# A change to a kernel

A Trainium2 kernel in Tile for eight cores. Each change is traced through the code before it is run; then its result is given, and at the end why.

## The inputs

From the reference program:

~~~python
kernel_name = 'mk_flamingo_gated_d2_seqx_r4_d7c4d1'
~~~

The reference program's inputs, by name, type and shape, before any split over the cores:

~~~text
x: bfloat16 [4, 1024, 256]
ctx_768: bfloat16 [4, 77, 192]
g_xattn: bfloat16 [2]
g_ffn: bfloat16 [2]
L0_xattn_Wq: bfloat16 [256, 256]
L0_xattn_bq: bfloat16 [256]
L0_xattn_Wk: bfloat16 [192, 256]
L0_xattn_bk: bfloat16 [256]
L0_xattn_Wv: bfloat16 [192, 256]
L0_xattn_bv: bfloat16 [256]
L0_ffn_gate_w: bfloat16 [8, 256]
L0_ffn_w1: bfloat16 [8, 512, 256]
L0_ffn_w2: bfloat16 [8, 256, 512]
L0_ffn_w3: bfloat16 [8, 512, 256]
L1_xattn_Wq: bfloat16 [256, 1024]
L1_xattn_Wk: bfloat16 [192, 1024]
L1_xattn_Wv: bfloat16 [192, 1024]
L1_xattn_Wo: bfloat16 [1024, 256]
L1_xattn_bo: bfloat16 [256]
L1_ffn_gate_w: bfloat16 [8, 256]
L1_ffn_w_gate: bfloat16 [8, 1024, 256]
L1_ffn_w_up: bfloat16 [8, 1024, 256]
L1_ffn_w_down: bfloat16 [8, 256, 1024]
~~~

## The kernel

This version passes the check below. Parts that the changes do not touch are left out, as marked.

~~~python
import numpy as np
from concourse import mybir
from concourse.kernels.custom_comms.operand import DstId, remote_transfer
from concourse.libnrt import PhysicalAddress, get_dma_mask_from_physical, logical_to_physical_core_id
BF = mybir.dt.bfloat16
F32 = mybir.dt.float32
ALU = mybir.AluOpType
ACTF = mybir.ActivationFunctionType
AX = mybir.AxisListType
GROUP = [list(range(8))]
P = 128
NT = 4
D = 256
LK = 77
HEADS = 16
LEVELS = 5
T = 32
EPS = 1e-5
def input_shard_spec():
    b = ("core_a", "core_b")
    return {
        "x": (b, "hbm", None),
        "ctx_768": (b, None, None),
        "L1_ffn_w_gate": ("hbm", None, None),
        "L1_ffn_w_up": ("hbm", None, None),
        "L1_ffn_w_down": ("hbm", None, None),
    }
def _route(arm, rank):
    lg = arm.logical
    src = logical_to_physical_core_id(lg, arm.node_id_4, trn_type="TRN2")
    dst = logical_to_physical_core_id(lg - lg % 8 + rank, arm.node_id_4, trn_type="TRN2")
    pa = PhysicalAddress.from_phys(dst)
    mask = get_dma_mask_from_physical(src, dst)
    return DstId(rid=pa.rid, pnc=pa.pnc), [e for e in range(16) if mask >> e & 1]
def _mask(engines):
    return sum(1 << e for e in engines)
def kernel(tc, ins, outs):
    nc = tc.nc
    V, A, G, PE = nc.vector, nc.scalar, nc.gpsimd, nc.tensor
    def full(k):
        t = ins[k]
        return t[tuple(slice(None) for _ in t.shape)]
# ... lines 43 to 50 left out
    ):
        def psA():
            return pa_pool.tile([P, 2, 512], F32, name="psa")
        def psB(dtype=F32):
            return pb_pool.tile([P, 512 if dtype == F32 else 1024], dtype, name="psb", tag="psb")
        xb = ap.tile([P, NT, D], BF, name="xb")
        nc.sync.dma_start(out=xb[:], in_=full("x").flatten_outer_dims().rearrange("(n p) d -> p n d", p=P))
        ctx = ap.tile([LK, 192], BF, name="ctx")
        A.dma_start(out=ctx[:], in_=full("ctx_768").flatten_outer_dims())
        def load_c(k, n, eng):
            t = wp.tile([P, 2, n], BF, name=k)
            eng.dma_start(out=t[:, 0, :], in_=ins[k][0:128, :])
            eng.dma_start(out=t[:64, 1, :], in_=ins[k][128:192, :])
            return t
        wk0 = load_c("L0_xattn_Wk", 256, A)
        bqk = cp.tile([P, 2, 2], BF, name="bqk")
# ... lines 67 to 69 left out
        wq0T = wp.tile([P, 2, D], BF, name="wq0T")
        nc.sync.dma_start_transpose(out=wq0T[:], in_=full("L0_xattn_Wq"))
        xT = ap.tile([P, 2, 512], BF, name="xT")
        nc.sync.dma_start_transpose(out=xT[:], in_=full("x").flatten_outer_dims())
        wv0 = load_c("L0_xattn_Wv", 256, A)
        bv = cp.tile([1, D], BF, name="bv")
        G.dma_start(out=bv[:], in_=full("L0_xattn_bv").unsqueeze(0))
        gin = cp.tile([P, 4], BF, name="gin")
        G.dma_start(out=gin[:, 0:2], in_=full("g_xattn").partition_broadcast(P))
        G.dma_start(out=gin[:, 2:4], in_=full("g_ffn").partition_broadcast(P))
        gws = cp.tile([8, 2, D], BF, name="gws")
        G.dma_start(out=gws[:, 0, :], in_=full("L0_ffn_gate_w"))
        G.dma_start(out=gws[:, 1, :], in_=full("L1_ffn_gate_w"))
        bo = cp.tile([1, D], BF, name="bo")
        G.dma_start(out=bo[:], in_=full("L1_xattn_bo").unsqueeze(0))
        def wbuf(shape, name):
            return bp.tile(shape, BF, name=name, tag="wbuf")
        w1T, w3T, w2T = [], [], []
        for e in range(8):
            if e % 2 == 0:
                a1 = wbuf([P, 2, 2, 512], f"w1T{e}")
                a3 = wbuf([P, 2, 2, 512], f"w3T{e}")
                a2 = wbuf([P, 2, 4, D], f"w2T{e}")
# ... lines 93 to 95 left out
            nc.sync.dma_start_transpose(out=w1T[e], in_=ins["L0_ffn_w1"][e])
            nc.sync.dma_start_transpose(out=w3T[e], in_=ins["L0_ffn_w3"][e])
            nc.sync.dma_start_transpose(out=w2T[e], in_=ins["L0_ffn_w2"][e])
        wk1 = load_c("L1_xattn_Wk", 1024, nc.sync)
        wv1 = load_c("L1_xattn_Wv", 1024, nc.sync)
        wq1T = wp.tile([P, 8, D], BF, name="wq1T")
        nc.sync.dma_start_transpose(out=wq1T[:], in_=full("L1_xattn_Wq"))
        wo1 = wp.tile([P, 8, D], BF, name="wo1")
        nc.sync.dma_start(out=wo1[:], in_=full("L1_xattn_Wo").rearrange("(t p) d -> p t d", p=P))
        wgT = [wbuf([P, 2, 1024], f"wgT{e}") for e in range(4)]
        wuT = [wbuf([P, 2, 1024], f"wuT{e}") for e in range(4)]
        wdT = [wbuf([P, 8, D], f"wdT{e}") for e in range(4)]
        for e in range(4):
# ... lines 109 to 111 left out
        identf = cp.tile([P, P], F32, name="identf")
        G.memset(identf[:], 0.0)
        G.affine_select(out=identf[:], in_=identf[:], compare_op=ALU.not_equal, fill=1.0,
                        base=0, pattern=[[-1, P]], channel_multiplier=1)
        ident = cp.tile([P, P], BF, name="ident")
        V.tensor_copy(out=ident[:], in_=identf[:])
        ones = cp.tile([P, P], BF, name="ones")
        V.memset(ones[:], 1.0)
        onesm = cp.tile([P, P], F32, name="onesm")
        V.memset(onesm[:], 1.0 / D)
        tri = cp.tile([P, P], BF, name="tri")
        G.affine_select(out=tri[:], in_=ones[:], compare_op=ALU.is_gt, fill=0.0,
                        base=0, pattern=[[1, P]], channel_multiplier=-1)
        iota256 = cp.tile([P, D], F32, name="iota256")
        G.iota(iota256[:], pattern=[[1, D]], base=0, channel_multiplier=0, allow_small_or_imprecise_dtypes=True)
        iob = cp.tile([P, D], BF, name="iob")
        V.tensor_copy(out=iob[:], in_=iota256[:])
        mhalf = cp.tile([P, NT], F32, name="mhalf")
        V.memset(mhalf[:], -0.5)
        tg = cp.tile([P, 4], F32, name="tg")
        A.activation(out=tg[:], in_=gin[:], func=ACTF.Tanh)
        def rstd_of(mv):
            ve = kp.tile([P, NT], F32, name="ve")
            G.tensor_scalar(out=ve[:], in0=mv[:, :, 1], scalar1=EPS, scalar2=None, op0=ALU.add)
            rs = kp.tile([P, NT], F32, name="rstd")
            G.tensor_tensor(out=rs[:], in0=ve[:], in1=mhalf[:], op=ALU.pow)
            return rs
        def stats(src):
            st = kp.tile([P, NT, 6], F32, name="bnst")
            mv = kp.tile([P, NT, 2], F32, name="bnmv")
            for i in range(NT):
                V.bn_stats(out=st[:, i, :], in_=src[:, i, :])
                V.bn_aggr(out=mv[:, i, :], in_=st[:, i, :])
            return mv, rstd_of(mv)
        ctxT = ap.tile([P, 2, LK], BF, name="ctxT")
        pt = psB(BF)
        PE.transpose(out=pt[:, 0:LK], in_=ctx[:, 0:128], identity=ident[:LK, :LK])
        PE.transpose(out=pt[:64, 128:128 + LK], in_=ctx[:, 128:192], identity=ident[:LK, :LK])
        V.tensor_copy(out=ctxT[:, 0, :], in_=pt[:, 0:LK])
        V.tensor_copy(out=ctxT[:64, 1, :], in_=pt[:64, 128:128 + LK])
        CK = ((0, 128), (1, 64))
# ... lines 153 to 157 left out
        kf = ap.tile([P, 2, LK], F32, name="kf")
        khl = ap.tile([P, 2, 2, LK], BF, name="khl")
# ... lines 160 to 162 left out
        V.tensor_copy(out=khl[:, 0], in_=kf[:])
        V.tensor_tensor(out=khl[:, 1], in0=kf[:], in1=khl[:, 0], op=ALU.subtract)
        bqr = ap.tile([P, 2, P], BF, name="bqr")
# ... lines 166 to 173 left out
        bbc = ap.tile([P, LK], F32, name="bbc")
        V.tensor_copy(out=bbc[:], in_=pb[:, 0:LK])
# ... lines 176 to 183 left out
        Af = ap.tile([P, 2, LK], F32, name="Af")
        V.tensor_copy(out=Af[:], in_=pA[:, 0:256].rearrange("p (t k) -> p t k", t=2)[:, :, 0:LK])
# ... lines 186 to 188 left out
        Ac = ap.tile([P, 2, LK], F32, name="Ac")
        V.tensor_tensor(out=Ac[:], in0=Af[:], in1=pm[:, 0:LK].unsqueeze(1).to_broadcast([P, 2, LK]), op=ALU.subtract)
        Ahl = ap.tile([P, 2, 2, LK], BF, name="Ahl")
        V.tensor_copy(out=Ahl[:, 0], in_=Ac[:])
        V.tensor_tensor(out=Ahl[:, 1], in0=Ac[:], in1=Ahl[:, 0], op=ALU.subtract)
# ... lines 194 to 197 left out
        vf = ap.tile([LK, D], F32, name="vf")
        A.copy(out=vf[:], in_=pv[:LK, 0:D])
        _, rstd0 = stats(xb)
        pS = psB()
        for i in range(NT):
            n = 0
# ... lines 204 to 208 left out
        lg = ap.tile([P, NT, LK], F32, name="lg")
# ... lines 210 to 212 left out
        nmx = kp.tile([P, NT], F32, name="nmx")
        V.tensor_reduce(out=nmx[:], in_=lg[:], axis=AX.X, op=ALU.max, negate=True)
        ex = ap.tile([P, NT, LK], F32, name="ex")
        sm = kp.tile([P, NT], F32, name="sm")
        for i in range(NT):
            A.activation(out=ex[:, i, :], in_=lg[:, i, :], func=ACTF.Exp, bias=nmx[:, i:i + 1], accum_out=sm[:, i:i + 1])
        rs = kp.tile([P, NT], F32, name="rs")
        V.reciprocal(out=rs[:], in_=sm[:])
        V.tensor_scalar(out=rs[:], in0=rs[:], scalar1=tg[:, 0:1], scalar2=None, op0=ALU.mult)
        pe_ = psB()
        for i in range(NT):
            PE.transpose(out=pe_[:LK, i * 128:(i + 1) * 128], in_=ex[:, i, :], identity=identf[:])
        eT = ap.tile([LK, 512], F32, name="eT")
        V.tensor_copy(out=eT[:], in_=pe_[:LK, :])
        acc = ap.tile([P, NT, D], F32, name="acc")
        for j in range(2):
            po = psB()
            for i in (2 * j, 2 * j + 1):
                o = po[:, (i % 2) * D:(i % 2 + 1) * D]
                PE.matmul(o, lhsT=eT[:, i * 128:(i + 1) * 128], rhs=vf[:], start=True, stop=True)
                V.scalar_tensor_tensor(out=acc[:, i, :], in0=o, scalar=rs[:, i:i + 1], in1=xb[:, i, :],
                                       op0=ALU.mult, op1=ALU.add)
        gwT = cp.tile([P, 2, 2, 8], F32, name="gwT")
        pt = psB(BF)
        for l in range(2):
            for dt in range(2):
                PE.transpose(out=pt[:, (l * 2 + dt) * 8:(l * 2 + dt + 1) * 8], in_=gws[:, l, dt * 128:(dt + 1) * 128],
                             identity=ident[:8, :8])
        V.tensor_copy(out=gwT[:].rearrange("p l t e -> p (l t e)"), in_=pt[:, 0:32])
        def normalize(mv, rstd, src, dst, dst_b=None):
            for i in range(NT):
                V.tensor_scalar(out=dst[:, i, :], in0=src[:, i, :], scalar1=mv[:, i, 0:1], scalar2=rstd[:, i:i + 1],
                                op0=ALU.subtract, op1=ALU.mult)
                if dst_b is not None:
                    A.copy(out=dst_b[:, i, :], in_=dst[:, i, :])
        def transpose_f32(src, dst_b, dst_f):
            for i in range(NT):
                p = psB()
                for dt in range(2):
                    PE.transpose(out=p[:, dt * 128:(dt + 1) * 128], in_=src[:, i, dt * 128:(dt + 1) * 128],
                                 identity=identf[:])
                pr = p[:, 0:256].rearrange("p (t k) -> p t k", t=2)
                if dst_b is not None:
                    A.copy(out=dst_b[:, :, i * 128:(i + 1) * 128], in_=pr)
                if dst_f is not None:
                    V.tensor_copy(out=dst_f[:, :, i * 128:(i + 1) * 128], in_=pr)
        def gate_logits(xnTf, l):
            p = psB()
            for i in range(NT):
                for dt in range(2):
                    PE.matmul(p[:, i * 8:(i + 1) * 8], lhsT=xnTf[:, dt, i * 128:(i + 1) * 128], rhs=gwT[:, l, dt, :],
                              start=dt == 0, stop=dt == 1)
            return p
        xn = ap.tile([P, NT, D], F32, name="xn", tag="f4", bufs=3)
        xnTf = ap.tile([P, 2, 512], F32, name="xnTf", tag="f4", bufs=3)
        xnT = ap.tile([P, 2, 512], BF, name="xnT")
# ... lines 269 to 272 left out
        gl = ap.tile([P, NT, 8], F32, name="gl")
        V.tensor_copy(out=gl[:].rearrange("p n e -> p (n e)"), in_=pg[:, 0:32])
        m8 = ap.tile([P, NT, 8], F32, name="m8")
        i8 = ap.tile([P, NT, 8], mybir.dt.uint32, name="i8")
# ... lines 277 to 279 left out
        i8f = ap.tile([P, NT, 2], F32, name="i8f")
        V.tensor_copy(out=i8f[:], in_=i8[:, :, 0:2])
        d12 = kp.tile([P, NT], F32, name="d12")
        V.tensor_tensor(out=d12[:], in0=m8[:, :, 1], in1=m8[:, :, 0], op=ALU.subtract)
        e12 = kp.tile([P, NT], F32, name="e12")
        A.activation(out=e12[:], in_=d12[:], func=ACTF.Exp)
        den = kp.tile([P, NT], F32, name="den")
        V.tensor_scalar(out=den[:], in0=e12[:], scalar1=1.0, scalar2=None, op0=ALU.add)
        wt = ap.tile([P, 2, NT], F32, name="wt")
        V.reciprocal(out=wt[:, 0, :], in_=den[:])
        V.tensor_scalar(out=wt[:, 0, :], in0=wt[:, 0, :], scalar1=tg[:, 2:3], scalar2=None, op0=ALU.mult)
        V.tensor_tensor(out=wt[:, 1, :], in0=wt[:, 0, :], in1=e12[:], op=ALU.mult)
        io8 = iota256[:, 0:8].unsqueeze(1).to_broadcast([P, NT, 8])
        wg = ap.tile([P, NT, 8], F32, name="wg")
        oh = [kp.tile([P, NT, 8], F32, name=f"oh{k}") for k in range(2)]
# ... lines 295 to 297 left out
        V.tensor_tensor(out=wg[:], in0=oh[0][:], in1=oh[1][:], op=ALU.add)
        for e in range(8):
            h = kp.tile([P, 4, 512], BF, name="h0", tag="t4", bufs=4)
            for f in range(4):
# ... lines 302 to 308 left out
                s = kp.tile([P, 512], BF, name="s0")
                A.activation(out=s[:], in_=pp[:, 0, :], func=ACTF.Silu)
                V.tensor_tensor(out=h[:, f, :], in0=pp[:, 1, :], in1=s[:], op=ALU.mult)
            for j in range(2):
                po = psB()
                for i in (2 * j, 2 * j + 1):
                    o = po[:, (i % 2) * D:(i % 2 + 1) * D]
                    for f in range(4):
                        PE.matmul(o, lhsT=h[:, f, i * 128:(i + 1) * 128], rhs=w2T[e][:, f, :], start=f == 0, stop=f == 3)
                    V.scalar_tensor_tensor(out=acc[:, i, :], in0=o, scalar=wg[:, i, e:e + 1], in1=acc[:, i, :],
                                           op0=ALU.mult, op1=ALU.add)
        kT1 = ap.tile([P, 8, LK], BF, name="kT1")
        vT1 = ap.tile([P, 8, LK], BF, name="vT1")
        for wsrc, dst in ((wk1, kT1), (wv1, vT1)):
            for q in range(2):
                p = psB()
                for t in range(4):
                    it = q * 4 + t
                    for c, n in CK:
                        PE.matmul(p[:, t * 128:t * 128 + LK], lhsT=wsrc[:n, c, it * 128:(it + 1) * 128], rhs=ctxT[:n, c, :],
                                  start=c == 0, stop=c == 1)
                A.copy(out=dst[:, q * 4:(q + 1) * 4, :], in_=p[:].rearrange("p (t k) -> p t k", t=4)[:, :, 0:LK])
        A1 = ap.tile([P, 2, HEADS, LK], BF, name="A1")
        for dt in range(2):
            for q in range(4):
                for par in range(2):
                    p = psB()
                    for t in range(2):
                        hh = q * 4 + t * 2 + par
                        lo = par * 64
                        PE.matmul(p[:, t * 128:t * 128 + LK], lhsT=wq1T[lo:lo + 64, hh // 2, dt * 128:(dt + 1) * 128],
                                  rhs=kT1[lo:lo + 64, hh // 2, :], start=True, stop=True)
                    A.mul(out=A1[:, dt, :, :].rearrange("p (q t r) k -> p q r t k", q=4, t=2)[:, q, par],
                          in_=p[:, 0:256].rearrange("p (t k) -> p t k", t=2)[:, :, 0:LK], mul=0.125)
        vo_d = nc.dram_tensor("vo_scratch", [HEADS, LK, D], BF)
        vo77 = [wbuf([LK, 8, D], f"vo77{u}") for u in range(2)]
        for q in range(4):
            for par in range(2):
                p = psB()
                for t in range(2):
                    hh = q * 4 + t * 2 + par
                    lo = par * 64
                    PE.matmul(p[:LK, t * D:(t + 1) * D], lhsT=vT1[lo:lo + 64, hh // 2, :], rhs=wo1[lo:lo + 64, hh // 2, :],
                              start=True, stop=True)
                A.copy(out=vo77[q // 2][:].rearrange("k (q t r) d -> k q r t d", q=2, t=2)[:, q % 2, par],
                       in_=p[:LK, :].rearrange("p (t d) -> p t d", t=2))
        for u in range(2):
            A.dma_start(out=vo_d[u * 8:(u + 1) * 8, :, :].rearrange("h k d -> k h d"), in_=vo77[u][:])
        JT = 10
        JL = HEADS * LK - 9 * 128
        vo = ap.tile([P, JT, D], BF, name="vo")
        vflat = vo_d[:, :, :].rearrange("h k d -> (h k) d")
        A.dma_start(out=vo[:, 0:9, :], in_=vflat[0:1152, :].rearrange("(t p) d -> p t d", p=P))
        A.dma_start(out=vo[:JL, 9, :], in_=vflat[1152:1232, :])
        mv, rstd = stats(acc)
        xn2 = ap.tile([P, NT, D], BF, name="xn2")
        normalize(mv, rstd, acc, xn2)
        xn2T = ap.tile([P, 2, 512], BF, name="xn2T")
# ... lines 367 to 372 left out
        for i in range(NT):
            at = kp.tile([P, HEADS, LK], BF, name="at")
            for u in range(2):
# ... lines 376 to 382 left out
                mx = kp.tile([P, 8], F32, name="mx")
                V.tensor_reduce(out=mx[:].rearrange("p (b h) -> p b h", b=2), in_=sv, axis=AX.X, op=ALU.max)
                df = kp.tile([P, 8, LK], F32, name="df")
# ... lines 386 to 388 left out
                ee = kp.tile([P, 8, LK], BF, name="ee")
                A.activation(out=ee[:], in_=df[:], func=ACTF.Exp)
                s1 = kp.tile([P, 8], F32, name="s1")
# ... lines 392 to 396 left out
            aT = kp.tile([P, JT, P], BF, name="aT")
# ... lines 398 to 417 left out
        xn3 = ap.tile([P, NT, D], F32, name="xn3", tag="f4", bufs=3)
        xn3b = ap.tile([P, NT, D], BF, name="xn3b")
        normalize(mv, rstd, acc, xn3, xn3b)
        xn3T = ap.tile([P, 2, 512], F32, name="xn3T", tag="f4", bufs=3)
# ... lines 422 to 424 left out
        mx = kp.tile([P, NT], F32, name="mx1")
        V.tensor_reduce(out=mx[:], in_=pgv, axis=AX.X, op=ALU.max)
        ge = ap.tile([P, NT, 8], F32, name="ge")
        V.tensor_tensor(out=ge[:], in0=pgv, in1=mx[:].unsqueeze(2).to_broadcast([P, NT, 8]), op=ALU.subtract)
        A.activation(out=ge[:], in_=ge[:], func=ACTF.Exp)
        sm = kp.tile([P, NT], F32, name="sm1")
        V.tensor_reduce(out=sm[:], in_=ge[:], axis=AX.X, op=ALU.add)
        V.reciprocal(out=sm[:], in_=sm[:])
        aff = ap.tile([P, 2, NT, 4], F32, name="aff")
        V.tensor_tensor(out=aff[:], in0=ge[:].rearrange("p n (g e) -> p g n e", g=2),
                        in1=sm[:].unsqueeze(1).unsqueeze(3).to_broadcast([P, 2, NT, 4]), op=ALU.mult)
        xg = ap.tile([P, 2, NT, D], BF, name="xg")
        ag = ap.tile([P, 2, NT, 4], F32, name="ag")
        ysum = ap.tile([P, 2, NT, D], BF, name="ysum")
        every = [wbuf([P, 2, NT, D], f"every{k}") for k in range(4)]
        for t in every:
            G.memset(t[:].rearrange("p r n d -> p (r n d)").bitcast(F32), 0.0)
        cc_cm = tc.collective(replica_groups=GROUP, shared_outs=[xg[:], ag[:], ysum[:]] + [t[:] for t in every], sems=4)
        cc = cc_cm.__enter__()
        for arm in tc.SwitchCoreId([mybir.EngineType.Pool], n=512):
            r = arm.logical % 8
            tr = []
            for q in (0, 1):
                dst, en = _route(arm, (r & 6) | q)
                mine = en[q * 8:q * 8 + 8]
                tr.append(remote_transfer(dst_ids=[dst], dma_engine_mask=_mask(mine), remote_sem=cc.sems[0].sem,
                                          src=aff[:, q], dst=ag[:, r & 1]))
            cc.remote_dma_fused(tr)
            tr = []
            for q in (0, 1):
                dst, en = _route(arm, (r & 6) | q)
                mine = en[q * 8:q * 8 + 8]
                tr.append(remote_transfer(dst_ids=[dst], dma_engine_mask=_mask(mine), remote_sem=cc.sems[1].sem,
                                          src=xn3b[:], dst=xg[:, r & 1]))
            cc.remote_dma_fused(tr)
        cc.wait_inc(cc.sems[0], 16, acquire=[ag[:]])
        cc.wait_inc(cc.sems[1], 16, acquire=[xg[:]])
        a = ag[:].rearrange("p g n e -> p (g n) e")
        step = 1.0 / T
        thr = ap.tile([P, 4, T], F32, name="thr")
        iot = iota256[:, 0:T].unsqueeze(1).to_broadcast([P, 4, T])
        V.tensor_scalar(out=thr[:], in0=iot, scalar1=step, scalar2=None, op0=ALU.mult)
        lo = ap.tile([P, 4], F32, name="lo")
        V.memset(lo[:], 0.0)
        for lv in range(LEVELS):
            mk = kp.tile([P, 8, 4, T], BF, name="mk")
            for t in range(8):
                V.tensor_tensor(out=mk[:, t], in0=a[:, t, :].unsqueeze(2).to_broadcast([P, 4, T]), in1=thr[:], op=ALU.is_ge)
            pc = psB()
            for t in range(8):
                PE.matmul(pc[:, 0:4 * T], lhsT=ones[:], rhs=mk[:, t].rearrange("p e t -> p (e t)"), start=t == 0, stop=t == 7)
            gk = kp.tile([P, 4, T], F32, name="gk")
            V.tensor_scalar(out=gk[:].rearrange("p e t -> p (e t)"), in0=pc[:, 0:4 * T], scalar1=255.5, scalar2=step,
                            op0=ALU.is_ge, op1=ALU.mult)
            nn = kp.tile([P, 4], F32, name="nn")
            V.tensor_reduce(out=nn[:], in_=gk[:], axis=AX.X, op=ALU.add)
            V.scalar_tensor_tensor(out=lo[:], in0=nn[:], scalar=-step, in1=lo[:], op0=ALU.add, op1=ALU.add)
            if lv < LEVELS - 1:
                step = step / T
                V.scalar_tensor_tensor(out=thr[:], in0=iot, scalar=step, in1=lo[:].unsqueeze(2).to_broadcast([P, 4, T]),
                                       op0=ALU.mult, op1=ALU.add)
        hi = kp.tile([P, 4], F32, name="hi")
        V.tensor_scalar(out=hi[:], in0=lo[:], scalar1=step, scalar2=None, op0=ALU.add)
        m2 = ap.tile([P, 8, 2, 4], BF, name="m2")
        V.tensor_tensor(out=m2[:, :, 0, :], in0=a, in1=hi[:].unsqueeze(1).to_broadcast([P, 8, 4]), op=ALU.is_ge)
        ge_lo = kp.tile([P, 8, 4], BF, name="ge_lo")
        V.tensor_tensor(out=ge_lo[:], in0=a, in1=lo[:].unsqueeze(1).to_broadcast([P, 8, 4]), op=ALU.is_ge)
        V.tensor_tensor(out=m2[:, :, 1, :], in0=ge_lo[:], in1=m2[:, :, 0, :], op=ALU.subtract)
        m2f = m2[:].rearrange("p t k e -> p (t k e)")
        pp_ = psB()
        PE.matmul(pp_[:, 0:64], lhsT=tri[:], rhs=m2f, start=True, stop=False)
        for s in range(1, 8):
            PE.matmul(pp_[:, s * 8:64], lhsT=ones[:], rhs=m2f[:, 0:64 - s * 8], start=False, stop=s == 7)
        pn = psB()
        for t in range(8):
            PE.matmul(pn[:, 0:8], lhsT=ones[:], rhs=m2f[:, t * 8:(t + 1) * 8], start=t == 0, stop=t == 7)
        cgt = kp.tile([P, 4], F32, name="cgt")
        V.tensor_copy(out=cgt[:], in_=pn[:, 0:4])
        ppv = pp_[:, 0:64].rearrange("p (t k e) -> p t k e", t=8, k=2)
        pe1 = kp.tile([P, 8, 4], F32, name="pe1")
        V.tensor_tensor(out=pe1[:], in0=ppv[:, :, 1, :], in1=cgt[:].unsqueeze(1).to_broadcast([P, 8, 4]), op=ALU.add)
        V.tensor_tensor(out=pe1[:], in0=pe1[:], in1=m2[:, :, 1, :], op=ALU.mult)
        pg1 = kp.tile([P, 8, 4], F32, name="pg1")
        V.tensor_tensor(out=pg1[:], in0=ppv[:, :, 0, :], in1=m2[:, :, 0, :], op=ALU.mult)
        V.tensor_tensor(out=pe1[:], in0=pe1[:], in1=pg1[:], op=ALU.add)
        un = kp.tile([P, 8, 4], F32, name="un")
        V.tensor_scalar(out=un[:], in0=ge_lo[:], scalar1=-4096.0, scalar2=4096.0, op0=ALU.mult, op1=ALU.add)
        pos = ap.tile([P, 8, 4], F32, name="pos")
        V.tensor_tensor(out=pos[:], in0=pe1[:], in1=un[:], op=ALU.add)
        ab = ap.tile([P, 8, 4], BF, name="ab")
        V.tensor_copy(out=ab[:], in_=a)
        xgt = xg[:].rearrange("p g n d -> p (g n) d")
        PT = [wbuf([P, 2, 8, P], f"PT{e}") for e in range(4)]
        xe = ap.tile([P, 4, 2, D], BF, name="xe")
        for e in range(4):
            Pm = kp.tile([P, 8, D], BF, name="Pm", tag="t4", bufs=4)
# ... lines 521 to 523 left out
            for dt in range(2):
                for t in range(8):
                    PE.matmul(px[:, dt * D:(dt + 1) * D], lhsT=xgt[:, t, dt * 128:(dt + 1) * 128], rhs=Pm[:, t, :],
                              start=t == 0, stop=t == 7)
            xi = kp.tile([P, 2, D], BF, name="xi")
# ... lines 529 to 534 left out
            gsl = kp.tile([P, 2], F32, name="gsl")
# ... lines 536 to 542 left out
            h = kp.tile([P, 8, D], BF, name="h1", tag="t4", bufs=4)
            for ip in range(4):
# ... lines 545 to 551 left out
                s_ = kp.tile([P, 512], BF, name="s1t")
# ... lines 553 to 556 left out
            for rh in range(2):
                for i in range(8):
                    PE.matmul(pd[:, rh * D:(rh + 1) * D], lhsT=h[:, i, rh * 128:(rh + 1) * 128], rhs=wdT[e][:, i, :],
                              start=i == 0, stop=i == 7)
                V.tensor_scalar(out=xe[:, e, rh, :], in0=pd[:, rh * D:(rh + 1) * D], scalar1=gsl[:, rh:rh + 1], scalar2=None,
                                op0=ALU.mult)
        yt = ap.tile([P, 8, D], BF, name="yt", tag="f4", bufs=3)
        for t in range(8):
            py = psB()
            n = 0
            for e in range(4):
                for rh in range(2):
                    PE.matmul(py[:, 0:D], lhsT=PT[e][:, rh, t, :], rhs=xe[:, e, rh, :], start=n == 0, stop=n == 7)
                    n += 1
            A.copy(out=yt[:, t, :], in_=py[:, 0:D])
        for arm in tc.SwitchCoreId([mybir.EngineType.Pool], n=512):
            r = arm.logical % 8
            tr = []
            for q in (0, 1):
                dst, en = _route(arm, (r & 6) | q)
                mine = en[q * 8:q * 8 + 8]
                tr.append(remote_transfer(dst_ids=[dst], dma_engine_mask=_mask(mine), remote_sem=cc.sems[2].sem,
                                          src=yt[:, q * 4:(q + 1) * 4, :], dst=ysum[:, r & 1]))
            cc.remote_dma_fused(tr)
        cc.wait_inc(cc.sems[2], 16, acquire=[ysum[:]])
        fin = ap.tile([P, NT, D], BF, name="fin")
        for i in range(NT):
            yy = kp.tile([P, D], BF, name="yy")
            V.tensor_tensor(out=yy[:], in0=ysum[:, 0, i, :], in1=ysum[:, 1, i, :], op=ALU.add)
            V.scalar_tensor_tensor(out=fin[:, i, :], in0=yy[:], scalar=tg[:, 3:4], in1=acc[:, i, :], op0=ALU.mult, op1=ALU.add)
        for arm in tc.SwitchCoreId([mybir.EngineType.Pool], n=512):
            r = arm.logical % 8
            dst, en = _route(arm, 0)
            cc.remote_dma_fused([remote_transfer(dst_ids=[dst], dma_engine_mask=_mask(en[:8]), remote_sem=cc.sems[3].sem,
                                                 src=fin[:], dst=every[r // 2][:, r % 2])])
            if r == 0:
                cc.wait_inc(cc.sems[3], 64, acquire=[t[:] for t in every])
        cc_cm.__exit__(None, None, None)
        of = outs[0][:, :, :].flatten_outer_dims().rearrange("(r n p) d -> p r n d", p=P, n=NT)
        for r in range(8):
            nc.sync.dma_start(out=of[:, r], in_=every[r // 2][:, r % 2])
~~~

## The check

Each version is built for the chip and then run in the instruction-level simulator with its race detector on. The run must end, and the outputs must be finite and agree with the reference within bounds. A version can fail by a data race, a semaphore race, a deadlock, NaN or inf, wrong values, a read of memory that it has not written, or a refusal by the build. The simulator fills memory that was never written with NaN and refuses most reads of bytes that still belong to an earlier tile. Tile gives a tile its slot at its first write; tiles of one tag take their slots in the order in which the code first writes them, while other ready work may be reordered; a deadlock over slots is found when the kernel is built.

## Change 1, to the kernel above

~~~diff
--- before.py
+++ after.py
@@ -84,6 +84,12 @@
         G.dma_start(out=bo[:], in_=full("L1_xattn_bo").unsqueeze(0))
         def wbuf(shape, name):
             return bp.tile(shape, BF, name=name, tag="wbuf")
+        wk1 = load_c("L1_xattn_Wk", 1024, nc.sync)
+        wv1 = load_c("L1_xattn_Wv", 1024, nc.sync)
+        wq1T = wp.tile([P, 8, D], BF, name="wq1T")
+        nc.sync.dma_start_transpose(out=wq1T[:], in_=full("L1_xattn_Wq"))
+        wo1 = wp.tile([P, 8, D], BF, name="wo1")
+        nc.sync.dma_start(out=wo1[:], in_=full("L1_xattn_Wo").rearrange("(t p) d -> p t d", p=P))
         w1T, w3T, w2T = [], [], []
         for e in range(8):
             if e % 2 == 0:
@@ -96,12 +102,6 @@
             nc.sync.dma_start_transpose(out=w1T[e], in_=ins["L0_ffn_w1"][e])
             nc.sync.dma_start_transpose(out=w3T[e], in_=ins["L0_ffn_w3"][e])
             nc.sync.dma_start_transpose(out=w2T[e], in_=ins["L0_ffn_w2"][e])
-        wk1 = load_c("L1_xattn_Wk", 1024, nc.sync)
-        wv1 = load_c("L1_xattn_Wv", 1024, nc.sync)
-        wq1T = wp.tile([P, 8, D], BF, name="wq1T")
-        nc.sync.dma_start_transpose(out=wq1T[:], in_=full("L1_xattn_Wq"))
-        wo1 = wp.tile([P, 8, D], BF, name="wo1")
-        nc.sync.dma_start(out=wo1[:], in_=full("L1_xattn_Wo").rearrange("(t p) d -> p t d", p=P))
         wgT = [wbuf([P, 2, 1024], f"wgT{e}") for e in range(4)]
         wuT = [wbuf([P, 2, 1024], f"wuT{e}") for e in range(4)]
         wdT = [wbuf([P, 8, D], f"wdT{e}") for e in range(4)]
@@ -126,6 +126,23 @@
         G.iota(iota256[:], pattern=[[1, D]], base=0, channel_multiplier=0, allow_small_or_imprecise_dtypes=True)
         iob = cp.tile([P, D], BF, name="iob")
         V.tensor_copy(out=iob[:], in_=iota256[:])
+        jcol = cp.tile([P, 1], F32, name="jcol")
+        pcol = cp.tile([P, 1], F32, name="pcol")
+        G.iota(pcol[:], pattern=[[0, 1]], base=0, channel_multiplier=1, allow_small_or_imprecise_dtypes=True)
+        sel4 = cp.tile([P, 4], F32, name="sel4")
+        G.memset(sel4[:], 0.0)
+        G.affine_select(out=sel4[:], in_=sel4[:], compare_op=ALU.not_equal, fill=1.0,
+                        base=0, pattern=[[-T, 4]], channel_multiplier=1)
+        blk = cp.tile([P, P], BF, name="blk")
+        G.memset(blk[:], 0.0)
+        jg = cp.tile([P, 1], F32, name="jg")
+        V.memset(jg[:], 0.0)
+        for g in range(4):
+            V.memset(blk[g * T:(g + 1) * T, g * T:(g + 1) * T], 1.0)
+            V.memset(jg[g * T:(g + 1) * T, :], float(g * T))
+        V.tensor_tensor(out=jcol[:], in0=pcol[:], in1=jg[:], op=ALU.subtract)
+        onef = cp.tile([P, P], F32, name="onef")
+        V.memset(onef[:], 1.0)
         mhalf = cp.tile([P, NT], F32, name="mhalf")
         V.memset(mhalf[:], -0.5)
         tg = cp.tile([P, 4], F32, name="tg")
@@ -197,6 +214,13 @@
         PE.matmul(pv[:LK, 0:D], lhsT=ones[0:1, 0:LK], rhs=bv[0:1, :], start=False, stop=True)
         vf = ap.tile([LK, D], F32, name="vf")
         A.copy(out=vf[:], in_=pv[:LK, 0:D])
+        gwT = cp.tile([P, 2, 2, 8], F32, name="gwT")
+        pt = psB(BF)
+        for l in range(2):
+            for dt in range(2):
+                PE.transpose(out=pt[:, (l * 2 + dt) * 8:(l * 2 + dt + 1) * 8], in_=gws[:, l, dt * 128:(dt + 1) * 128],
+                             identity=ident[:8, :8])
+        V.tensor_copy(out=gwT[:].rearrange("p l t e -> p (l t e)"), in_=pt[:, 0:32])
         _, rstd0 = stats(xb)
         pS = psB()
         for i in range(NT):
@@ -216,6 +240,17 @@
         sm = kp.tile([P, NT], F32, name="sm")
         for i in range(NT):
             A.activation(out=ex[:, i, :], in_=lg[:, i, :], func=ACTF.Exp, bias=nmx[:, i:i + 1], accum_out=sm[:, i:i + 1])
+        kT1 = ap.tile([P, 8, LK], BF, name="kT1")
+        vT1 = ap.tile([P, 8, LK], BF, name="vT1")
+        for wsrc, dst in ((wk1, kT1), (wv1, vT1)):
+            for q in range(2):
+                p = psB()
+                for t in range(4):
+                    it = q * 4 + t
+                    for c, n in CK:
+                        PE.matmul(p[:, t * 128:t * 128 + LK], lhsT=wsrc[:n, c, it * 128:(it + 1) * 128], rhs=ctxT[:n, c, :],
+                                  start=c == 0, stop=c == 1)
+                A.copy(out=dst[:, q * 4:(q + 1) * 4, :], in_=p[:].rearrange("p (t k) -> p t k", t=4)[:, :, 0:LK])
         rs = kp.tile([P, NT], F32, name="rs")
         V.reciprocal(out=rs[:], in_=sm[:])
         V.tensor_scalar(out=rs[:], in0=rs[:], scalar1=tg[:, 0:1], scalar2=None, op0=ALU.mult)
@@ -232,13 +267,6 @@
                 PE.matmul(o, lhsT=eT[:, i * 128:(i + 1) * 128], rhs=vf[:], start=True, stop=True)
                 V.scalar_tensor_tensor(out=acc[:, i, :], in0=o, scalar=rs[:, i:i + 1], in1=xb[:, i, :],
                                        op0=ALU.mult, op1=ALU.add)
-        gwT = cp.tile([P, 2, 2, 8], F32, name="gwT")
-        pt = psB(BF)
-        for l in range(2):
-            for dt in range(2):
-                PE.transpose(out=pt[:, (l * 2 + dt) * 8:(l * 2 + dt + 1) * 8], in_=gws[:, l, dt * 128:(dt + 1) * 128],
-                             identity=ident[:8, :8])
-        V.tensor_copy(out=gwT[:].rearrange("p l t e -> p (l t e)"), in_=pt[:, 0:32])
         def normalize(mv, rstd, src, dst, dst_b=None):
             for i in range(NT):
                 V.tensor_scalar(out=dst[:, i, :], in0=src[:, i, :], scalar1=mv[:, i, 0:1], scalar2=rstd[:, i:i + 1],
@@ -263,6 +291,38 @@
                     PE.matmul(p[:, i * 8:(i + 1) * 8], lhsT=xnTf[:, dt, i * 128:(i + 1) * 128], rhs=gwT[:, l, dt, :],
                               start=dt == 0, stop=dt == 1)
             return p
+        A1 = ap.tile([P, 2, HEADS, LK], BF, name="A1")
+        for dt in range(2):
+            for q in range(4):
+                for par in range(2):
+                    p = psB()
+                    for t in range(2):
+                        hh = q * 4 + t * 2 + par
+                        lo = par * 64
+                        PE.matmul(p[:, t * 128:t * 128 + LK], lhsT=wq1T[lo:lo + 64, hh // 2, dt * 128:(dt + 1) * 128],
+                                  rhs=kT1[lo:lo + 64, hh // 2, :], start=True, stop=True)
+                    A.mul(out=A1[:, dt, :, :].rearrange("p (q t r) k -> p q r t k", q=4, t=2)[:, q, par],
+                          in_=p[:, 0:256].rearrange("p (t k) -> p t k", t=2)[:, :, 0:LK], mul=0.125)
+        vo_d = nc.dram_tensor("vo_scratch", [HEADS, LK, D], BF)
+        vo77 = [wbuf([LK, 8, D], f"vo77{u}") for u in range(2)]
+        for q in range(4):
+            for par in range(2):
+                p = psB()
+                for t in range(2):
+                    hh = q * 4 + t * 2 + par
+                    lo = par * 64
+                    PE.matmul(p[:LK, t * D:(t + 1) * D], lhsT=vT1[lo:lo + 64, hh // 2, :], rhs=wo1[lo:lo + 64, hh // 2, :],
+                              start=True, stop=True)
+                A.copy(out=vo77[q // 2][:].rearrange("k (q t r) d -> k q r t d", q=2, t=2)[:, q % 2, par],
+                       in_=p[:LK, :].rearrange("p (t d) -> p t d", t=2))
+        for u in range(2):
+            A.dma_start(out=vo_d[u * 8:(u + 1) * 8, :, :].rearrange("h k d -> k h d"), in_=vo77[u][:])
+        JT = 10
+        JL = HEADS * LK - 9 * 128
+        vo = ap.tile([P, JT, D], BF, name="vo")
+        vflat = vo_d[:, :, :].rearrange("h k d -> (h k) d")
+        A.dma_start(out=vo[:, 0:9, :], in_=vflat[0:1152, :].rearrange("(t p) d -> p t d", p=P))
+        A.dma_start(out=vo[:JL, 9, :], in_=vflat[1152:1232, :])
         xn = ap.tile([P, NT, D], F32, name="xn", tag="f4", bufs=3)
         xnTf = ap.tile([P, 2, 512], F32, name="xnTf", tag="f4", bufs=3)
         xnT = ap.tile([P, 2, 512], BF, name="xnT")
@@ -317,49 +377,6 @@
                         PE.matmul(o, lhsT=h[:, f, i * 128:(i + 1) * 128], rhs=w2T[e][:, f, :], start=f == 0, stop=f == 3)
                     V.scalar_tensor_tensor(out=acc[:, i, :], in0=o, scalar=wg[:, i, e:e + 1], in1=acc[:, i, :],
                                            op0=ALU.mult, op1=ALU.add)
-        kT1 = ap.tile([P, 8, LK], BF, name="kT1")
-        vT1 = ap.tile([P, 8, LK], BF, name="vT1")
-        for wsrc, dst in ((wk1, kT1), (wv1, vT1)):
-            for q in range(2):
-                p = psB()
-                for t in range(4):
-                    it = q * 4 + t
-                    for c, n in CK:
-                        PE.matmul(p[:, t * 128:t * 128 + LK], lhsT=wsrc[:n, c, it * 128:(it + 1) * 128], rhs=ctxT[:n, c, :],
-                                  start=c == 0, stop=c == 1)
-                A.copy(out=dst[:, q * 4:(q + 1) * 4, :], in_=p[:].rearrange("p (t k) -> p t k", t=4)[:, :, 0:LK])
-        A1 = ap.tile([P, 2, HEADS, LK], BF, name="A1")
-        for dt in range(2):
-            for q in range(4):
-                for par in range(2):
-                    p = psB()
-                    for t in range(2):
-                        hh = q * 4 + t * 2 + par
-                        lo = par * 64
-                        PE.matmul(p[:, t * 128:t * 128 + LK], lhsT=wq1T[lo:lo + 64, hh // 2, dt * 128:(dt + 1) * 128],
-                                  rhs=kT1[lo:lo + 64, hh // 2, :], start=True, stop=True)
-                    A.mul(out=A1[:, dt, :, :].rearrange("p (q t r) k -> p q r t k", q=4, t=2)[:, q, par],
-                          in_=p[:, 0:256].rearrange("p (t k) -> p t k", t=2)[:, :, 0:LK], mul=0.125)
-        vo_d = nc.dram_tensor("vo_scratch", [HEADS, LK, D], BF)
-        vo77 = [wbuf([LK, 8, D], f"vo77{u}") for u in range(2)]
-        for q in range(4):
-            for par in range(2):
-                p = psB()
-                for t in range(2):
-                    hh = q * 4 + t * 2 + par
-                    lo = par * 64
-                    PE.matmul(p[:LK, t * D:(t + 1) * D], lhsT=vT1[lo:lo + 64, hh // 2, :], rhs=wo1[lo:lo + 64, hh // 2, :],
-                              start=True, stop=True)
-                A.copy(out=vo77[q // 2][:].rearrange("k (q t r) d -> k q r t d", q=2, t=2)[:, q % 2, par],
-                       in_=p[:LK, :].rearrange("p (t d) -> p t d", t=2))
-        for u in range(2):
-            A.dma_start(out=vo_d[u * 8:(u + 1) * 8, :, :].rearrange("h k d -> k h d"), in_=vo77[u][:])
-        JT = 10
-        JL = HEADS * LK - 9 * 128
-        vo = ap.tile([P, JT, D], BF, name="vo")
-        vflat = vo_d[:, :, :].rearrange("h k d -> (h k) d")
-        A.dma_start(out=vo[:, 0:9, :], in_=vflat[0:1152, :].rearrange("(t p) d -> p t d", p=P))
-        A.dma_start(out=vo[:JL, 9, :], in_=vflat[1152:1232, :])
         mv, rstd = stats(acc)
         xn2 = ap.tile([P, NT, D], BF, name="xn2")
         normalize(mv, rstd, acc, xn2)
@@ -433,68 +450,91 @@
         aff = ap.tile([P, 2, NT, 4], F32, name="aff")
         V.tensor_tensor(out=aff[:], in0=ge[:].rearrange("p n (g e) -> p g n e", g=2),
                         in1=sm[:].unsqueeze(1).unsqueeze(3).to_broadcast([P, 2, NT, 4]), op=ALU.mult)
-        xg = ap.tile([P, 2, NT, D], BF, name="xg")
-        ag = ap.tile([P, 2, NT, 4], F32, name="ag")
-        ysum = ap.tile([P, 2, NT, D], BF, name="ysum")
         every = [wbuf([P, 2, NT, D], f"every{k}") for k in range(4)]
         for t in every:
             G.memset(t[:].rearrange("p r n d -> p (r n d)").bitcast(F32), 0.0)
-        cc_cm = tc.collective(replica_groups=GROUP, shared_outs=[xg[:], ag[:], ysum[:]] + [t[:] for t in every], sems=4)
+        xgp = ap.tile([P, NT, D], BF, name="xgp")
+        agp = ap.tile([P, NT, 4], F32, name="agp")
+        ysum = ap.tile([P, NT, D], BF, name="ysum")
+        par = cp.tile([P, 2], F32, name="par")
+        cc_cm = tc.collective(replica_groups=GROUP, shared_outs=[xgp[:], agp[:], ysum[:]] + [t[:] for t in every], sems=6)
         cc = cc_cm.__enter__()
         for arm in tc.SwitchCoreId([mybir.EngineType.Pool], n=512):
             r = arm.logical % 8
-            tr = []
-            for q in (0, 1):
-                dst, en = _route(arm, (r & 6) | q)
-                mine = en[q * 8:q * 8 + 8]
-                tr.append(remote_transfer(dst_ids=[dst], dma_engine_mask=_mask(mine), remote_sem=cc.sems[0].sem,
-                                          src=aff[:, q], dst=ag[:, r & 1]))
-            cc.remote_dma_fused(tr)
-            tr = []
-            for q in (0, 1):
-                dst, en = _route(arm, (r & 6) | q)
-                mine = en[q * 8:q * 8 + 8]
-                tr.append(remote_transfer(dst_ids=[dst], dma_engine_mask=_mask(mine), remote_sem=cc.sems[1].sem,
-                                          src=xn3b[:], dst=xg[:, r & 1]))
-            cc.remote_dma_fused(tr)
-        cc.wait_inc(cc.sems[0], 16, acquire=[ag[:]])
-        cc.wait_inc(cc.sems[1], 16, acquire=[xg[:]])
-        a = ag[:].rearrange("p g n e -> p (g n) e")
+            dst, en = _route(arm, r ^ 1)
+            cc.remote_dma_fused([remote_transfer(dst_ids=[dst], dma_engine_mask=_mask(en), remote_sem=cc.sems[0].sem,
+                                                 src=aff[:, 1 - (r & 1)], dst=agp[:])])
+            cc.remote_dma_fused([remote_transfer(dst_ids=[dst], dma_engine_mask=_mask(en), remote_sem=cc.sems[1].sem,
+                                                 src=xn3b[:], dst=xgp[:])])
+            G.memset(par[:, 0:1], float(r & 1))
+            G.memset(par[:, 1:2], float(1 - (r & 1)))
+        a = ap.tile([P, 8, 4], F32, name="a")
+        own = kp.tile([P, NT, 4], F32, name="own")
+        V.tensor_scalar(out=own[:], in0=aff[:, 0], scalar1=par[:, 1:2], scalar2=None, op0=ALU.mult)
+        V.scalar_tensor_tensor(out=a[:, 0:4, :], in0=aff[:, 1], scalar=par[:, 0:1], in1=own[:], op0=ALU.mult, op1=ALU.add)
+        qm = ap.tile([P, 2, P], BF, name="qm")
+        for k in range(2):
+            V.tensor_scalar(out=qm[:, k, :], in0=ones[:], scalar1=par[:, k:k + 1], scalar2=None, op0=ALU.mult)
+        cc.wait_inc(cc.sems[0], 16, acquire=[agp[:]])
+        V.tensor_copy(out=a[:, 4:8, :], in_=agp[:])
+        ar = ap.tile([P, 8, P], F32, name="ar")
+        prow = psA()
+        for t in range(8):
+            PE.matmul(prow[:, t // 4, (t % 4) * 128:(t % 4 + 1) * 128],
+                      lhsT=a[:, t, :].unsqueeze(2).to_broadcast([P, 4, T]), rhs=identf[:], start=True, stop=True)
+            if t % 4 == 3:
+                eng = A.copy if t == 3 else V.tensor_copy
+                eng(out=ar[:, t - 3:t + 1, :].rearrange("p t k -> p (t k)"), in_=prow[:, t // 4, :])
+        arf = ar[:].rearrange("p t k -> p (t k)")
         step = 1.0 / T
-        thr = ap.tile([P, 4, T], F32, name="thr")
-        iot = iota256[:, 0:T].unsqueeze(1).to_broadcast([P, 4, T])
-        V.tensor_scalar(out=thr[:], in0=iot, scalar1=step, scalar2=None, op0=ALU.mult)
-        lo = ap.tile([P, 4], F32, name="lo")
-        V.memset(lo[:], 0.0)
+        thr = kp.tile([P, 1], F32, name="thr")
+        V.tensor_scalar(out=thr[:], in0=jcol[:], scalar1=step, scalar2=None, op0=ALU.mult)
+        lo1 = kp.tile([P, 1], F32, name="lo1")
+        V.memset(lo1[:], 0.0)
+        junk = ap.tile([P, 1024], BF, name="junk")
         for lv in range(LEVELS):
-            mk = kp.tile([P, 8, 4, T], BF, name="mk")
-            for t in range(8):
-                V.tensor_tensor(out=mk[:, t], in0=a[:, t, :].unsqueeze(2).to_broadcast([P, 4, T]), in1=thr[:], op=ALU.is_ge)
+            cnt = kp.tile([P, 1], F32, name="cnt")
+            V.tensor_scalar(out=junk[:], in0=arf, scalar1=thr[:], scalar2=None, op0=ALU.is_ge, op1=ALU.add, accum_out=cnt[:])
+            gk = kp.tile([P, 1], BF, name="gk")
+            V.tensor_scalar(out=gk[:], in0=cnt[:], scalar1=255.5, scalar2=step, op0=ALU.is_ge, op1=ALU.mult)
             pc = psB()
-            for t in range(8):
-                PE.matmul(pc[:, 0:4 * T], lhsT=ones[:], rhs=mk[:, t].rearrange("p e t -> p (e t)"), start=t == 0, stop=t == 7)
-            gk = kp.tile([P, 4, T], F32, name="gk")
-            V.tensor_scalar(out=gk[:].rearrange("p e t -> p (e t)"), in0=pc[:, 0:4 * T], scalar1=255.5, scalar2=step,
-                            op0=ALU.is_ge, op1=ALU.mult)
-            nn = kp.tile([P, 4], F32, name="nn")
-            V.tensor_reduce(out=nn[:], in_=gk[:], axis=AX.X, op=ALU.add)
-            V.scalar_tensor_tensor(out=lo[:], in0=nn[:], scalar=-step, in1=lo[:], op0=ALU.add, op1=ALU.add)
+            PE.matmul(pc[:, 0:1], lhsT=blk[:], rhs=gk[:], start=True, stop=True)
+            base = kp.tile([P, 1], F32, name="base")
+            V.tensor_scalar(out=base[:], in0=lo1[:], scalar1=-step, scalar2=None, op0=ALU.add)
+            lo2 = kp.tile([P, 1], F32, name="lo2")
+            if lv < LEVELS - 1:
+                nb = kp.tile([P, 1], F32, name="nb")
+                V.scalar_tensor_tensor(out=nb[:], in0=jcol[:], scalar=step / T, in1=base[:], op0=ALU.mult, op1=ALU.add)
+                thr = kp.tile([P, 1], F32, name="thr")
+                V.tensor_tensor(out=thr[:], in0=pc[:, 0:1], in1=nb[:], op=ALU.add)
+            V.tensor_tensor(out=lo2[:], in0=pc[:, 0:1], in1=base[:], op=ALU.add)
+            lo1 = lo2
             if lv < LEVELS - 1:
                 step = step / T
-                V.scalar_tensor_tensor(out=thr[:], in0=iot, scalar=step, in1=lo[:].unsqueeze(2).to_broadcast([P, 4, T]),
-                                       op0=ALU.mult, op1=ALU.add)
-        hi = kp.tile([P, 4], F32, name="hi")
-        V.tensor_scalar(out=hi[:], in0=lo[:], scalar1=step, scalar2=None, op0=ALU.add)
+        lsel = kp.tile([P, 2, 4], F32, name="lsel")
+        V.tensor_scalar(out=lsel[:, 0, :], in0=sel4[:], scalar1=lo1[:], scalar2=None, op0=ALU.mult)
+        V.scalar_tensor_tensor(out=lsel[:, 1, :], in0=sel4[:], scalar=step, in1=lsel[:, 0, :], op0=ALU.mult, op1=ALU.add)
+        plo = psB()
+        PE.matmul(plo[:, 0:8], lhsT=onef[:], rhs=lsel[:].rearrange("p k e -> p (k e)"), start=True, stop=True)
+        lohi = kp.tile([P, 2, 4], F32, name="lohi")
+        V.tensor_copy(out=lohi[:].rearrange("p k e -> p (k e)"), in_=plo[:, 0:8])
+        lo, hi = lohi[:, 0, :], lohi[:, 1, :]
         m2 = ap.tile([P, 8, 2, 4], BF, name="m2")
-        V.tensor_tensor(out=m2[:, :, 0, :], in0=a, in1=hi[:].unsqueeze(1).to_broadcast([P, 8, 4]), op=ALU.is_ge)
+        V.tensor_tensor(out=m2[:, :, 0, :], in0=a[:], in1=hi.unsqueeze(1).to_broadcast([P, 8, 4]), op=ALU.is_ge)
         ge_lo = kp.tile([P, 8, 4], BF, name="ge_lo")
-        V.tensor_tensor(out=ge_lo[:], in0=a, in1=lo[:].unsqueeze(1).to_broadcast([P, 8, 4]), op=ALU.is_ge)
+        V.tensor_tensor(out=ge_lo[:], in0=a[:], in1=lo.unsqueeze(1).to_broadcast([P, 8, 4]), op=ALU.is_ge)
         V.tensor_tensor(out=m2[:, :, 1, :], in0=ge_lo[:], in1=m2[:, :, 0, :], op=ALU.subtract)
         m2f = m2[:].rearrange("p t k e -> p (t k e)")
         pp_ = psB()
         PE.matmul(pp_[:, 0:64], lhsT=tri[:], rhs=m2f, start=True, stop=False)
-        for s in range(1, 8):
-            PE.matmul(pp_[:, s * 8:64], lhsT=ones[:], rhs=m2f[:, 0:64 - s * 8], start=False, stop=s == 7)
+        for s in range(1, 4):
+            for g in (0, 32):
+                PE.matmul(pp_[:, g + s * 8:g + 32], lhsT=ones[:], rhs=m2f[:, g:g + 32 - s * 8], start=False, stop=False)
+        for s in range(4):
+            for k, g in enumerate((0, 32)):
+                PE.matmul(pp_[:, g:g + 32].rearrange("p (t c) -> p t c", t=4), lhsT=qm[:, k, :],
+                          rhs=m2[:, 4 - 4 * k + s].rearrange("p k e -> p (k e)").unsqueeze(1).to_broadcast([P, 4, 8]),
+                          start=False, stop=s == 3 and k == 1)
         pn = psB()
         for t in range(8):
             PE.matmul(pn[:, 0:8], lhsT=ones[:], rhs=m2f[:, t * 8:(t + 1) * 8], start=t == 0, stop=t == 7)
@@ -512,8 +552,8 @@
         pos = ap.tile([P, 8, 4], F32, name="pos")
         V.tensor_tensor(out=pos[:], in0=pe1[:], in1=un[:], op=ALU.add)
         ab = ap.tile([P, 8, 4], BF, name="ab")
-        V.tensor_copy(out=ab[:], in_=a)
-        xgt = xg[:].rearrange("p g n d -> p (g n) d")
+        V.tensor_copy(out=ab[:], in_=a[:])
+        cc.wait_inc(cc.sems[1], 16, acquire=[xgp[:]])
         PT = [wbuf([P, 2, 8, P], f"PT{e}") for e in range(4)]
         xe = ap.tile([P, 4, 2, D], BF, name="xe")
         for e in range(4):
@@ -523,7 +563,7 @@
             px = psB()
             for dt in range(2):
                 for t in range(8):
-                    PE.matmul(px[:, dt * D:(dt + 1) * D], lhsT=xgt[:, t, dt * 128:(dt + 1) * 128], rhs=Pm[:, t, :],
+                    PE.matmul(px[:, dt * D:(dt + 1) * D], lhsT=(xn3b if t < 4 else xgp)[:, t % 4, dt * 128:(dt + 1) * 128], rhs=Pm[:, t, :],
                               start=t == 0, stop=t == 7)
             xi = kp.tile([P, 2, D], BF, name="xi")
             V.tensor_copy(out=xi[:].rearrange("p t r -> p (t r)"), in_=px[:])
@@ -560,38 +600,45 @@
                               start=i == 0, stop=i == 7)
                 V.tensor_scalar(out=xe[:, e, rh, :], in0=pd[:, rh * D:(rh + 1) * D], scalar1=gsl[:, rh:rh + 1], scalar2=None,
                                 op0=ALU.mult)
-        yt = ap.tile([P, 8, D], BF, name="yt", tag="f4", bufs=3)
-        for t in range(8):
+        def scatter(t):
             py = psB()
             n = 0
             for e in range(4):
                 for rh in range(2):
                     PE.matmul(py[:, 0:D], lhsT=PT[e][:, rh, t, :], rhs=xe[:, e, rh, :], start=n == 0, stop=n == 7)
                     n += 1
-            A.copy(out=yt[:, t, :], in_=py[:, 0:D])
-        for arm in tc.SwitchCoreId([mybir.EngineType.Pool], n=512):
-            r = arm.logical % 8
-            tr = []
-            for q in (0, 1):
-                dst, en = _route(arm, (r & 6) | q)
-                mine = en[q * 8:q * 8 + 8]
-                tr.append(remote_transfer(dst_ids=[dst], dma_engine_mask=_mask(mine), remote_sem=cc.sems[2].sem,
-                                          src=yt[:, q * 4:(q + 1) * 4, :], dst=ysum[:, r & 1]))
-            cc.remote_dma_fused(tr)
-        cc.wait_inc(cc.sems[2], 16, acquire=[ysum[:]])
+            return py
+        yt = ap.tile([P, NT, D], BF, name="yt")
         fin = ap.tile([P, NT, D], BF, name="fin")
-        for i in range(NT):
-            yy = kp.tile([P, D], BF, name="yy")
-            V.tensor_tensor(out=yy[:], in0=ysum[:, 0, i, :], in1=ysum[:, 1, i, :], op=ALU.add)
-            V.scalar_tensor_tensor(out=fin[:, i, :], in0=yy[:], scalar=tg[:, 3:4], in1=acc[:, i, :], op0=ALU.mult, op1=ALU.add)
-        for arm in tc.SwitchCoreId([mybir.EngineType.Pool], n=512):
-            r = arm.logical % 8
-            dst, en = _route(arm, 0)
-            cc.remote_dma_fused([remote_transfer(dst_ids=[dst], dma_engine_mask=_mask(en[:8]), remote_sem=cc.sems[3].sem,
-                                                 src=fin[:], dst=every[r // 2][:, r % 2])])
-            if r == 0:
-                cc.wait_inc(cc.sems[3], 64, acquire=[t[:] for t in every])
+        for n in range(NT):
+            py = scatter(4 + n)
+            A.copy(out=yt[:, n, :], in_=py[:, 0:D])
+            if n % 2 == 1:
+                for arm in tc.SwitchCoreId([mybir.EngineType.Pool], n=512):
+                    r = arm.logical % 8
+                    dst, en = _route(arm, r ^ 1)
+                    cc.remote_dma_fused([remote_transfer(dst_ids=[dst], dma_engine_mask=_mask(en),
+                                                         remote_sem=cc.sems[2 + n // 2].sem,
+                                                         src=yt[:, n - 1:n + 1, :], dst=ysum[:, n - 1:n + 1, :])])
+        for n in range(NT):
+            py = scatter(n)
+            V.scalar_tensor_tensor(out=acc[:, n, :], in0=py[:, 0:D], scalar=tg[:, 3:4], in1=acc[:, n, :],
+                                   op0=ALU.mult, op1=ALU.add)
+            if n % 2 == 1:
+                hs = slice(n - 1, n + 1)
+                cc.wait_inc(cc.sems[2 + n // 2], 16, acquire=[ysum[:, hs, :]])
+                V.scalar_tensor_tensor(out=fin[:, hs, :], in0=ysum[:, hs, :], scalar=tg[:, 3:4], in1=acc[:, hs, :],
+                                       op0=ALU.mult, op1=ALU.add)
+                for arm in tc.SwitchCoreId([mybir.EngineType.Pool], n=512):
+                    r = arm.logical % 8
+                    dst, en = _route(arm, 0)
+                    cc.remote_dma_fused([remote_transfer(dst_ids=[dst], dma_engine_mask=_mask(en[:8]),
+                                                         remote_sem=cc.sems[4 + n // 2].sem,
+                                                         src=fin[:, hs, :], dst=every[r // 2][:, r % 2, hs, :])])
+                    if r == 0:
+                        cc.wait_inc(cc.sems[4 + n // 2], 64, acquire=[t[:, :, hs, :] for t in every])
         cc_cm.__exit__(None, None, None)
         of = outs[0][:, :, :].flatten_outer_dims().rearrange("(r n p) d -> p r n d", p=P, n=NT)
-        for r in range(8):
-            nc.sync.dma_start(out=of[:, r], in_=every[r // 2][:, r % 2])
+        for h in range(2):
+            for r in range(8):
+                (nc.sync if r % 2 else A).dma_start(out=of[:, r, 2 * h:2 * h + 2], in_=every[r // 2][:, r % 2, 2 * h:2 * h + 2])
~~~

### Trace

1. The diff, in order.
   - Loads of `wk1`, `wv1`, `wq1T`, `wo1` (pool `wp`) move ahead of the expert weight loads on the sync queue.
   - New constants `jcol`, `pcol`, `sel4`, `blk`, `jg`, `onef` in `cp`.
   - `gwT` and its PSUM tile (tag `psb`) move ahead of `stats(xb)`.
   - `kT1`/`vT1` (4 `psb` tiles) move between the exponentials and the first attention output.
   - `A1` (16 `psb` tiles), `vo77` (2 tiles of tag `wbuf`, 8 `psb` tiles) and `vo` move ahead of `xn` and so ahead of the layer-0 expert loop.
   - The exchange becomes pairwise: `xgp`, `agp`, `ysum`, `par`, six semaphores.
   - Threshold search is rebuilt on `ar`, `junk`, `cnt`, `blk`; prefix sums use `qm`.
   - `xgt` is replaced by `xn3b`/`xgp`; scatter, final sum, gather and stores are split in halves.

2. Moved loads. `wk1` and the rest have their own names in `wp` and are written by DMA before any reader. Moving them only delays expert weights on the sync queue. Closed.

3. Constants. `pcol` is written by the iota, `jg` by the memsets, and both precede `jcol`. The `blk` memsets start at partitions 0, 32, 64, 96 with 32 rows each. `sel4` is one at partitions 0, 32, 64, 96 in columns 0 to 3. Closed.

4. `gwT` reads `gws` and `ident`, both written earlier; its readers come later. `kT1` reads `wk1` and `ctxT`; `ctxT` is written far above. `A1` reads `wq1T` and `kT1`. Producers stand before consumers, so no NaN source appears here.

5. Does the new place of `vo77` have a slot? `wbuf` allocates `bp.tile(shape, BF, name=name, tag="wbuf")`, so every such tile shares one ring. First writes, in code order:
   - e = 0, 2, 4, 6: three tiles each, 12 tiles;
   - `wgT`, `wuT`, `wdT`: four each, tiles 13 to 24;
   - `vo770` is tile 25, `vo771` tile 26.
   
   `[P, 2, 2, 512]` BF is 4096 bytes per partition, as are `[P, 2, 1024]`, `[P, 8, D]` and `vo77`'s `[LK, 8, D]`. The slot count stands in the left-out lines 43 to 50, so it must be bounded.

6. Bound on the slots, from printed tiles of the passing kernel at one buffer per pool (an undercount).
   - `wp`: wk0, wv0, wq0T at 1024 each plus four at 4096: 19456 bytes.
   - `ap`: xb, xT, eT, xnT, xn2, xn2T, xn3b and fin at 2048 are 16384. The `f4` ring is 3 × 4096 = 12288. acc, xg, ysum and xe are 16384. vo is 5120, A1 4928; kT1, vT1, lg and ex are 4928; kf, khl, Af, Ac and Ahl are 3080; vf 1024, thr 512, bqr 512, ctx 384, ctxT and bbc 616. Together 66160.
   - `kp`: the `t4` ring 4 × 4096 = 16384; at and df 4928, ee 1232, aT 2560, mk 2048, s0, xi and s1t 3072, gk and yy 1024. Together 31248.
   - `cp`: identf, onesm 1024; ident, ones, tri 768; iota256 1024; iob 512; gws 1024; bv, bo 1024. Together 5376.
   
   The sum is 122240. The Trainium skill's SBUF page gives about 208 KiB usable per partition. About 90,600 bytes remain, which is 22 slots of 4096. These tiles are drawn from pools opened in one header whose closing `):` is printed, so they coexist. Therefore the ring holds at most 22, below the 24 weight tiles.

7. What must happen before tile 25 gets a slot? With 22 slots, tiles 23 and 24 take the slots of the first two released tiles and `vo770` the third. Fewer slots demand more releases. The earliest tiles are `w1T0`, `w3T0`, `w2T0`, each shared by experts e and e+1 (`if e % 2 == 0`). `w2T0` is read by `rhs=w2T[e][:, f, :]` into `po = psB()` for e = 0 and 1. Tile releases a slot only after all accessors. Those readers are in the expert loop, which now comes after the `vo77` block in the code. In the old order the loop preceded `vo77`, so the releases came first.

8. Could the scheduler simply run the expert loop before the `vo77` copies, since ready work may be reordered? The PSUM tag decides this. Each of the 8 trips over (q, par) takes a fresh `p = psB()` and frees it only after `A.copy(out=vo77[q // 2]...`. The PSUM has 8 banks per partition, as the Trainium skill's PSUM page states. One `psA` tile `[P, 2, 512]` F32 is 4096 bytes, 2 banks, so `psb` has at most 6 one-bank slots.
   - First trip, q=0, par=0: the matmuls fill a bank; the copy wants `vo770`, which has no slot.
   - Middle trip, the sixth: all at most 6 banks now hold uncopied results.
   - Trips seven and eight: no `psb` slot is free.
   
   Later `psb` tiles must be first written after these. They include the `p = psB()` of `transpose_f32`, and `po = psB()` of expert 0, which is the only destination of the `w2T` reads.

9. The cycle, therefore: `vo770`'s copy waits for a `wbuf` slot; the slot waits for the layer-0 expert reads; expert 0's `po` waits for a `psb` slot in order behind the eight `vo` tiles; those wait for the `vo770` copy. Does a smaller `wbuf` count break it? No: it only makes `wgT` and its neighbours wait on expert reads as well, still ahead of `vo77` in the ring. Does a smaller `psb` count break it? No, the banks only fill sooner. The chain holds for every count the space allows.

10. Remaining places, briefly. `agp` gets 16 from one peer transfer and `wait_inc(..., 16)` matches; `sems[4 + n // 2]` gets eight transfers of `en[:8]`, 64, with the same per-transfer count of 8 that gave 64 before. `qm` contributes the peer's tokens only to the higher-ranked half, since `par` holds r & 1 and its complement. `junk` is write-only. None of these is reached if the slot cycle stands.

11. Weighing: the search and exchange rewrite shows no fault in these checks. The moved `vo77` block meets a cycle between the `wbuf` and `psb` tags that does not depend on timing, because slots are taken in code order. A deadlock over slots is expected, found while the kernel is built, ahead of any numeric or race outcome.

Verdict before the run: it deadlocks (chance of passing: 4 in 100).

### Result

The version was refused by the build.

~~~text
AssertionError: matmul: the stationary operand (lhsT) lowers to [[32, 128], [1, 4], [0, 32]], which must be a [K, M] pattern with exactly one free dimension (got 3 dims including the partition dim); slice or rearrange lhsT so its free dims merge (the compiler back end: "RHS AP can only have one free dimension")
~~~

## Trying a fix

The message refuses a stationary operand of [[32, 128], [1, 4], [0, 32]]: 128 partitions at a row of 32 elements, which is `a` ([P, 8, 4]), then four experts and 32 repeats of step 0. The change's `lhsT=a[:, t, :].unsqueeze(2).to_broadcast([P, 4, T])` brings it in; steps 1 and 0 cannot merge. A repair can write the repeats out as 128 adjacent elements. A full `f4` ring tile, 32 × T F32, is 4096 bytes and fits without growing the ring. Swapping the operands would give another orientation. The other printed stationary operands have one free dimension. The refusal comes before slots are assigned, so steps 5 to 9 remain open; `vo77`'s tag is the faulty part of that move, and the `t4` ring holds the same size.

~~~diff
--- before.py
+++ after.py
@@ -305,5 +305,5 @@
                           in_=p[:, 0:256].rearrange("p (t k) -> p t k", t=2)[:, :, 0:LK], mul=0.125)
         vo_d = nc.dram_tensor("vo_scratch", [HEADS, LK, D], BF)
-        vo77 = [wbuf([LK, 8, D], f"vo77{u}") for u in range(2)]
+        vo77 = [kp.tile([LK, 8, D], BF, name=f"vo77{u}", tag="t4", bufs=4) for u in range(2)]
         for q in range(4):
             for par in range(2):
@@ -479,8 +479,10 @@
         V.tensor_copy(out=a[:, 4:8, :], in_=agp[:])
         ar = ap.tile([P, 8, P], F32, name="ar")
+        ae = ap.tile([P, 32, T], F32, name="ae", tag="f4", bufs=3)
+        V.tensor_copy(out=ae[:], in_=a[:].rearrange("p t e -> p (t e)").unsqueeze(2).to_broadcast([P, 32, T]))
         prow = psA()
         for t in range(8):
             PE.matmul(prow[:, t // 4, (t % 4) * 128:(t % 4 + 1) * 128],
-                      lhsT=a[:, t, :].unsqueeze(2).to_broadcast([P, 4, T]), rhs=identf[:], start=True, stop=True)
+                      lhsT=ae[:, t * 4:(t + 1) * 4, :].rearrange("p e j -> p (e j)"), rhs=identf[:], start=True, stop=True)
             if t % 4 == 3:
                 eng = A.copy if t == 3 else V.tensor_copy
~~~

Each stationary slice of `ae` is 128 adjacent elements, so the refusal goes. `ae` waits only for an earlier `f4` tile whose readers all stand before it. The `vo77` tiles are the first two of four `t4` slots and wait for nothing, which opens the cycle with the experts. Neither ring grows. Risks are the change's own added tiles against the space left, and the untested `accum_out` form and semaphore halves. Chance of passing: 66 in 100.

The patched version passed the check.

The run confirms that `ae` is a legal stationary operand and that the patched version builds and agrees with the reference; it was not run on a chip. The patch cures the refusal. No run tested the `vo77` hunk alone, so the try's "the faulty part" is not proven. One copy fills `ae` from all of `a`, so the matmuls for `t` below 4 now wait for `agp` too, an overlap given up.

## Why change 1 failed

The deciding rule, exactly one free dimension for the stationary operand, comes from the message. Two free dimensions like these, [1, 4] and [0, 32], merge only if the outer step equals inner step × inner count. Here that product is 0 × `T` = 0 and the outer step is 1, for every `t`. Before the change the search passed `ones[:]` as `lhsT` and kept its broadcasts on Vector operands. In `ae`, the inner product is 1 × 32, equal to the outer step.

On a chip. The build refuses this version, so no program exists and nothing reaches a chip.

The trace in hindsight. No step visited `lhsT=a[:, t, :].unsqueeze(2).to_broadcast([P, 4, T])`. Step 1 reduced it to "rebuilt on `ar`", and step 10 went from `agp` and `qm` to `junk`. Its legality as a stationary operand was assumed.

The byte sums of step 6 recount correctly: 122240 used, about 90,600 left, 22 slots. The slot cycle of steps 5 to 9 was never run: the message neither confirms nor refutes it, and the patched version does not have it, since `vo77` moves to `tag="t4", bufs=4` in the same patch.

Step 11 ranked the deadlock first and the verdict named it, but the build reported the operand instead. The operand assertion likely fires when the matmul is issued, before slots are scheduled.

To carry over. When a change puts a broadcast, sliced or rearranged view into a matmul's `lhsT`, write out its [step, count] pairs and check that the free dimensions merge into one. Do this before ranking a scheduling fault first, because an operand check can refuse the instruction earlier.
